# A change to a kernel

A Trainium2 kernel in Tile for eight cores. Each change is traced through the code before it is run; then its result is given, and at the end why.

## The kernel

This version passes the check below.

~~~python
import numpy as np
import ml_dtypes
import concourse.bass as bass
from concourse import mybir
BF = mybir.dt.bfloat16
F32 = mybir.dt.float32
ACT = mybir.ActivationFunctionType
OP = mybir.AluOpType
AX = mybir.AxisListType
ET = mybir.EngineType
SHARD = ("core_a", "core_b", "hbm")
NB, L, D, F, E0, E1 = 4, 128, 128, 512, 4, 8
HD, WR = 42, 84
GROUPS = [(0, 2), (2, 2)]
def input_shard_spec():
    return {"x": (SHARD, None, None), "cond_1024": (SHARD, None)}
def kernel(tc, ins, outs):
    nc = tc.nc
    ins = {k: v[tuple(slice(None) for _ in v.shape)] for k, v in ins.items()}
    out = outs[0][:, :, :]
    V, S, PE, GP, SY = nc.vector, nc.scalar, nc.tensor, nc.gpsimd, nc.sync
    cst = np.zeros((128, 128 + 3), np.float32)
    cst[:, :128] = np.eye(128)
    cst[:HD, 128] = 1.0
    cst[HD:WR, 129] = 1.0
    cst[WR:, 130] = 1.0
    cst_d = nc.inline_tensor(cst.astype(ml_dtypes.bfloat16), name="ident_seg")
    with (
        tc.sbuf_pool(name="wp", bufs=1) as wp,
        tc.sbuf_pool(name="sp", bufs=2) as sp,
        tc.psum_pool(name="pm", bufs=5) as pm,
        tc.psum_pool(name="pa", bufs=2) as pa,
        tc.psum_pool(name="ps", bufs=1) as psm,
        tc.manual_schedule(engines={ET.PE, ET.Activation, ET.DVE, ET.SP, ET.Pool}),
        nc.allow_low_precision(reason="bf16 matmul operands"),
        nc.allow_non_contiguous_dma(reason="small rows"),
    ):
        def mm_tile(shape, dt=F32):
            return pm.tile(shape, dt, name="mm", tag="mm")
        def sm_tile(shape, dt=F32):
            return psm.tile(shape, dt, name="sm", tag="sm")
        def wt(shape, dt, name):
            return wp.tile(shape, dt, name=name)
        xt = wt([128, NB, D], BF, "xt")
        SY.dma_start(out=xt[:], in_=ins["x"].rearrange("b l d -> l b d"))
        cs = wt([128, 131], BF, "cs")
        S.dma_start(out=cs[:], in_=cst_d[:])
        ident, seg = cs[:, 0:128], cs[:, 128:131]
        bTb = wt([128, 6, 4], BF, "bTb")
        rows = wt([25, 128], BF, "rows")
        S.dma_start(out=bTb[:, 4, :], in_=ins["L0_cond_sb1"].rearrange("(p c) -> p c", c=4))
        S.dma_start(out=rows[0:4, :], in_=ins["cond_1024"])
        S.dma_start(out=rows[9:25, :], in_=ins["L1_cond_W_router"].rearrange("e (h d) -> (e h) d", h=2))
        S.dma_start(out=bTb[:, 0:4, :], in_=ins["L0_cond_eb1"].rearrange("e (p c) -> p e c", c=4))
        S.dma_start(out=rows[4:8, :], in_=ins["L0_cond_eb2"])
        S.dma_start(out=rows[8:9, :], in_=ins["L0_cond_sb2"].unsqueeze(0))
        w1a = wt([128, 5, F], BF, "w1a")
        w2a = wt([128, 5, 4, D], BF, "w2a")
        w1 = {e: w1a[:, e, :] for e in range(5)}
        w2 = {e: w2a[:, e] for e in range(5)}
        def load_w1(e, n=1):
            if e == 4:
                SY.dma_start(out=w1a[:, 4, :], in_=ins["L0_cond_sw1"])
            else:
                SY.dma_start(out=w1a[:, e:e + n, :], in_=ins["L0_cond_ew1"][e:e + n].rearrange("e d f -> d e f"))
        def load_w2(e, n=1):
            if e == 4:
                SY.dma_start(out=w2a[:, 4], in_=ins["L0_cond_sw2"].rearrange("(p c) d -> p c d", c=4))
            else:
                SY.dma_start(out=w2a[:, e:e + n], in_=ins["L0_cond_ew2"][e:e + n].rearrange("e (p c) d -> p e c d", c=4))
        gw = wt([128, 3, 4], BF, "gw")
        GP.dma_start(out=gw[:], in_=ins["L0_cond_gate_w"].rearrange("(s d) e -> d s e", s=3))
        tw = wt([128, 8], BF, "tw")
        GP.dma_start(out=tw[:], in_=ins["L0_cond_time_w"])
        gtb = wt([128, 20], BF, "gtb")
        GP.dma_start(out=gtb[:, 0:4], in_=ins["L0_cond_gate_b"].partition_broadcast(128))
        GP.dma_start(out=gtb[:, 4:12], in_=ins["L0_cond_time_b"].partition_broadcast(128))
        wrg = wt([128, 2, 8], BF, "wrg")
        GP.dma_start(out=wrg[:, 0, :], in_=ins["L0_ffn_w_router"])
        GP.dma_start(out=wrg[:, 1, :], in_=ins["L0_ffn_w_gating"])
        GP.dma_start(out=gtb[:, 12:20], in_=ins["L1_cond_router_bias"].partition_broadcast(128))
        GP.dma_start(out=bTb[:, 5, :], in_=ins["L1_ffn_b1"].rearrange("(p c) -> p c", c=4))
        u1 = wt([128, 32], BF, "u1")
        GP.dma_start(out=u1[:], in_=ins["L1_ffn_U1"])
        u2 = wt([128, 4, 32], BF, "u2")
        GP.dma_start(out=u2[:], in_=ins["L1_ffn_U2"].rearrange("(p c) r -> p c r", c=4))
        v2 = wt([32, 128], BF, "v2")
        GP.dma_start(out=v2[:], in_=ins["L1_ffn_V2"])
        v1 = wt([128, F], BF, "v1")
        for j in range(4):
            GP.dma_start(out=v1[32 * j:32 * j + 32, :], in_=ins["L1_ffn_V1"])
        b2b = wt([128, 128], BF, "b2b")
        GP.dma_start(out=b2b[:], in_=ins["L1_ffn_b2"].partition_broadcast(128))
        load_w1(4)
        load_w1(0)
        load_w1(3)
        load_w1(1, 2)
        load_w2(4)
        load_w2(0)
        load_w2(3)
        load_w2(1, 2)
        wga = wt([128, E1, F], BF, "wga")
        wua = wt([128, E1, F], BF, "wua")
        wda = wt([128, E1, 4, D], BF, "wda")
        wg = [wga[:, e, :] for e in range(E1)]
        wu = [wua[:, e, :] for e in range(E1)]
        wd = [wda[:, e] for e in range(E1)]
        def load_g(e):
            SY.dma_start(out=wga[:, e:e + 2, :], in_=ins["L0_ffn_w_gate"][e:e + 2].rearrange("e d f -> d e f"))
        def load_u(e):
            SY.dma_start(out=wua[:, e:e + 2, :], in_=ins["L0_ffn_w_up"][e:e + 2].rearrange("e d f -> d e f"))
        def load_d(e):
            SY.dma_start(out=wda[:, e:e + 2], in_=ins["L0_ffn_w_down"][e:e + 2].rearrange("e (p c) d -> p e c d", c=4))
        rw1 = wt([128, 8, D], BF, "rw1")
        sw13 = wt([128, 2, 4, D], BF, "sw13")
        rw2 = wt([128, 8, 128], BF, "rw2")
        sw2 = wt([128, 2, 256], BF, "sw2")
        load_g(0)
        load_u(0)
        SY.dma_start(out=rw1[:], in_=ins["L1_cond_r_w1"].rearrange("e f d -> (e f) d").rearrange("(p j) d -> p j d", j=8))
        SY.dma_start(out=sw13[:, 0], in_=ins["L1_cond_s_w1"].rearrange("e f d -> (e f) d").rearrange("(p j) d -> p j d", j=4))
        SY.dma_start(out=sw13[:, 1], in_=ins["L1_cond_s_w3"].rearrange("e f d -> (e f) d").rearrange("(p j) d -> p j d", j=4))
        load_d(0)
        load_g(2)
        load_u(2)
        load_d(2)
        SY.dma_start(out=rw2[:], in_=ins["L1_cond_r_w2"].rearrange("e d f -> d e f"))
        SY.dma_start(out=sw2[:], in_=ins["L1_cond_s_w2"].rearrange("e d f -> d e f"))
        for e in (4, 6):
            load_g(e)
            load_u(e)
            load_d(e)
        def ch(w, c):
            return w.rearrange("d (p c) -> d c p", c=4)[:, c, :]
        ones = wt([128, 128], F32, "ones")
        V.memset(ones[:], 1.0)
        warm = wt([128, 1], F32, "warm")
        S.activation(out=warm[:], in_=ones[:, 0:1], func=ACT.Gelu_apprx_tanh)
        xps = mm_tile([128, NB, 128], BF)
        for b in range(NB):
            PE.transpose(xps[:, b, :], xt[:, b, :], ident)
        xT = wt([128, NB, L], BF, "xT")
        V.tensor_copy(out=xT[:, 0:2, :], in_=xps[:, 0:2, :])
        S.activation(out=xT[:, 2:4, :], in_=xps[:, 2:4, :], func=ACT.Copy)
        agg = sm_tile([128, 3, NB])
        for b in range(NB):
            PE.matmul(agg[:, :, b], lhsT=xt[:, b, :], rhs=seg, start=True, stop=True, skip_group_check=True)
        bT = wt([128, 6, 4], F32, "bT")
        V.tensor_copy(out=bT[:, 4, :], in_=bTb[:, 4, :])
        aggs = wt([128, 3, NB], F32, "aggs")
        V.tensor_copy(out=aggs[:], in_=agg[:])
        acc_c = pa.tile([128, NB, L], F32, name="acc", tag="acc")
        hA = {e: wt([128, 4, NB, L], BF, f"hA{e}") for e in range(5)}
        def a_up(e, c):
            lo = HD if e == 2 else 0
            p = mm_tile([128, NB, L - lo])
            PE.matmul(p[:], lhsT=ch(w1[e], c), rhs=xT[:, :, lo:L], start=True, stop=True)
            S.activation(out=hA[e][:, c, :, lo:L], in_=p[:], func=ACT.Gelu_apprx_tanh, bias=bT[:, e, c:c + 1])
        def a_scale(e):
            lo = HD if e == 2 else 0
            for b in range(NB):
                V.tensor_scalar(out=hA[e][:, :, b, lo:L], in0=hA[e][:, :, b, lo:L], scalar1=wbe[:, b, e:e + 1], scalar2=None, op0=OP.mult)
        def a_down(e, c):
            for lo, hi in {1: [(0, HD), (WR, L)], 2: [(HD, L)]}.get(e, [(0, L)]):
                PE.matmul(acc_c[:, :, lo:hi], lhsT=w2[e][:, c, :], rhs=hA[e][:, c, :, lo:hi], start=e == 4 and c == 0,
                          stop=e == 2 and c == 3, skip_group_check=True)
        for c in range(4):
            a_up(4, c)
        rps = sm_tile([128, 25], BF)
        PE.transpose(rps[:, 0:25], rows[:], ident[0:25, 0:25])
        rT = wt([128, 25], F32, "rT")
        V.tensor_copy(out=rT[:], in_=rps[:, 0:25])
        condT, eb2T, sb2T = rT[:, 0:4], rT[:, 4:8], rT[:, 8:9]
        wrx = rT[:, 9:25].rearrange("p (e h) -> p h e", h=2)
        V.tensor_copy(out=bT[:, 0:4, :], in_=bTb[:, 0:4, :])
        th = wt([128, 4], F32, "th")
        S.activation(out=th[:], in_=condT, func=ACT.Tanh, scale=0.5)
        gws = wt([128, 3, 4], F32, "gws")
        V.tensor_scalar(out=gws[:, 0:2, :], in0=gw[:, 1:3, :], scalar1=1.0 / 86, scalar2=None, op0=OP.mult)
        V.tensor_tensor(out=gws[:, 2, :], in0=gws[:, 0, :], in1=gws[:, 1, :], op=OP.add)
        V.scalar_tensor_tensor(out=gws[:], in0=gw[:, 0, :].unsqueeze(1).to_broadcast([128, 3, 4]), scalar=1.0 / 128, in1=gws[:], op0=OP.mult, op1=OP.add)
        prod = wt([128, 64 + 48], F32, "prod")
        V.tensor_tensor(
            out=prod[:, 64:112].rearrange("p (s b e) -> p s b e", s=3, b=4),
            in0=aggs.unsqueeze(3).to_broadcast([128, 3, 4, 4]), in1=gws.unsqueeze(2).to_broadcast([128, 3, 4, 4]), op=OP.mult)
        bpr = wt([128, 48], F32, "bpr")
        V.tensor_scalar(out=bpr[:, 0:32].rearrange("p (b k) -> p b k", k=8), in0=gtb[:, 4:12].unsqueeze(1).to_broadcast([128, 4, 8]),
                        scalar1=1.0 / 128, scalar2=None, op0=OP.mult)
        V.tensor_scalar(out=bpr[:, 32:48].rearrange("p (b k) -> p b k", k=4), in0=gtb[:, 0:4].unsqueeze(1).to_broadcast([128, 4, 4]),
                        scalar1=1.0 / 128, scalar2=None, op0=OP.mult)
        sc = wt([128, 4], F32, "sc")
        V.scalar_tensor_tensor(out=sc[:], in0=th[:], scalar=1.0, in1=condT, op0=OP.add, op1=OP.mult)
        V.scalar_tensor_tensor(
            out=prod[:, 0:32].rearrange("p (b k) -> p b k", k=8),
            in0=sc.unsqueeze(2).to_broadcast([128, 4, 8]), scalar=0.5, in1=tw.unsqueeze(1).to_broadcast([128, 4, 8]), op0=OP.mult, op1=OP.mult)
        a_up(0, 0)
        lps = sm_tile([128, 48])
        PE.matmul(lps[:, 32:48], lhsT=ones[:], rhs=bpr[:, 32:48], start=True, stop=False, skip_group_check=True)
        for s in range(3):
            PE.matmul(lps[:, 32:48], lhsT=ones[:], rhs=prod[:, 64 + 16 * s:80 + 16 * s], start=False, stop=s == 2, skip_group_check=True)
        PE.matmul(lps[:, 0:32], lhsT=ones[:], rhs=bpr[:, 0:32], start=True, stop=False, skip_group_check=True)
        PE.matmul(lps[:, 0:32], lhsT=ones[:], rhs=prod[:, 0:32], start=False, stop=True, skip_group_check=True)
        lg = wt([128, 48], F32, "lg")
        V.tensor_copy(out=lg[:], in_=lps[:])
        md = lg[:, 0:32].rearrange("p (b k) -> p b k", k=8)
        g4 = wt([128, 4, 4], F32, "g4")
        V.scalar_tensor_tensor(out=g4[:], in0=md[:, :, 0:4], scalar=1.0, in1=lg[:, 32:48].rearrange("p (b e) -> p b e", e=4), op0=OP.add, op1=OP.mult)
        V.tensor_tensor(out=g4[:], in0=g4[:], in1=md[:, :, 4:8], op=OP.add)
        for c in range(1, 4):
            a_up(0, c)
        def exp_parts(shape, tag, power):
            t = sp.tile(shape, F32, name=tag + "t", tag=tag + "t")
            r = sp.tile(shape, F32, name=tag + "r", tag=tag + "r")
            def on_act(src):
                S.activation(out=t[:], in_=src, func=ACT.Tanh, scale=0.5 / power)
            def on_dve(dst):
                V.tensor_scalar(out=r[:], in0=t[:], scalar1=-1.0, scalar2=1.0, op0=OP.mult, op1=OP.add)
                V.reciprocal(out=r[:], in_=r[:])
                V.scalar_tensor_tensor(out=r[:], in0=t[:], scalar=1.0, in1=r[:], op0=OP.add, op1=OP.mult)
                k = power
                while k > 1:
                    V.tensor_tensor(out=dst if k == 2 else r[:], in0=r[:], in1=r[:], op=OP.mult)
                    k //= 2
            return on_act, on_dve
        S4 = [128, 4, 4]
        m1 = wt([128, 4], F32, "m1")
        V.tensor_reduce(out=m1[:], in_=g4[:], axis=AX.X, op=OP.max)
        gd = wt(S4, F32, "gd")
        V.tensor_tensor(out=gd[:], in0=g4[:], in1=m1.unsqueeze(2).to_broadcast(S4), op=OP.subtract)
        a_up(3, 0)
        ex_act, ex_dve = exp_parts(S4, "ge", 2)
        ex_act(gd[:])
        a_up(3, 1)
        gq = wt(S4, F32, "gq")
        V.tensor_scalar(out=gq[:], in0=gd[:], scalar1=0.0, scalar2=-3.0e38, op0=OP.is_ge, op1=OP.mult)
        V.tensor_tensor(out=gq[:], in0=gq[:], in1=gd[:], op=OP.add)
        m2 = wt([128, 4], F32, "m2")
        V.tensor_reduce(out=m2[:], in_=gq[:], axis=AX.X, op=OP.max)
        sel = wt(S4, F32, "sel")
        V.tensor_tensor(out=sel[:], in0=gd[:], in1=m2.unsqueeze(2).to_broadcast(S4), op=OP.is_ge)
        ex = wt(S4, F32, "ex")
        ex_dve(ex[:])
        z = wt([128, 2, 4], F32, "z")
        V.tensor_tensor(out=sel[:], in0=sel[:], in1=ex[:], op=OP.mult)
        V.tensor_reduce(out=z[:, 0, :], in_=ex[:], axis=AX.X, op=OP.add)
        V.tensor_reduce(out=z[:, 1, :], in_=sel[:], axis=AX.X, op=OP.add)
        V.scalar_tensor_tensor(out=z[:, 0, :], in0=z[:, 0, :], scalar=1e-8, in1=z[:, 1, :], op0=OP.mult, op1=OP.add)
        V.reciprocal(out=z[:, 0, :], in_=z[:, 0, :])
        wbe = wt(S4, F32, "wbe")
        V.tensor_tensor(out=wbe[:], in0=sel[:], in1=z[:, 0, :].unsqueeze(2).to_broadcast(S4), op=OP.mult)
        a_up(3, 2)
        a_up(3, 3)
        a_scale(0)
        for c in range(4):
            a_up(1, c)
            a_down(4, c)
        a_scale(3)
        for c in range(4):
            a_up(2, c)
            a_down(0, c)
        pb = wt(S4, F32, "pb")
        V.tensor_tensor(out=pb[:], in0=wbe[:], in1=eb2T.unsqueeze(1).to_broadcast(S4), op=OP.mult)
        cb = wt([128, 4, 3], F32, "cb")
        V.tensor_reduce(out=cb[:, :, 2], in_=pb[:], axis=AX.X, op=OP.add)
        V.tensor_scalar(out=cb[:, :, 2], in0=cb[:, :, 2], scalar1=sb2T, scalar2=None, op0=OP.add)
        V.tensor_tensor(out=cb[:, :, 0], in0=cb[:, :, 2], in1=pb[:, :, 2], op=OP.subtract)
        V.tensor_tensor(out=cb[:, :, 1], in0=cb[:, :, 2], in1=pb[:, :, 1], op=OP.subtract)
        a_scale(1)
        wrgf = wt([128, 16], F32, "wrgf")
        V.tensor_copy(out=wrgf[:, 0:8], in_=wrg[:, 0, :])
        V.tensor_scalar(out=wrgf[:, 8:16], in0=wrg[:, 1, :], scalar1=10.0, scalar2=None, op0=OP.mult)
        wrxf = wt([128, 8], F32, "wrxf")
        V.tensor_copy(out=wrxf[:], in_=wrx[:, 0, :])
        V.tensor_copy(out=bT[:, 5, :], in_=bTb[:, 5, :])
        V.tensor_tensor(
            out=prod[:, 32:64].rearrange("p (b k) -> p b k", k=8),
            in0=condT.unsqueeze(2).to_broadcast([128, 4, 8]), in1=wrx[:, 1, :].unsqueeze(1).to_broadcast([128, 4, 8]), op=OP.mult)
        a_scale(2)
        for e in (3, 1, 2):
            for c in range(4):
                a_down(e, c)
        rw1T = wt([128, 8, 16, 8], BF, "rw1T")
        sw13T = wt([128, 2, 4, 32, 4], BF, "sw13T")
        ru = wt([128, 12, 32], BF, "ru")
        u2T = wt([32, 4, 128], BF, "u2T")
        uv = wt([128, 4, 128], BF, "uv")
        def prep_r(i):
            p = mm_tile([128, 4, 128], BF)
            for j in range(4):
                PE.transpose(p[:, j, :], rw1[:, 4 * i + j, :], ident)
            S.activation(out=rw1T.rearrange("d e p j -> d j (e p)")[:, 4 * i:4 * i + 4, :], in_=p[:], func=ACT.Copy)
        def prep_s(i):
            p = mm_tile([128, 4, 128], BF)
            for j in range(4):
                PE.transpose(p[:, j, :], sw13[:, i, j, :], ident)
            S.activation(out=sw13T[:, i].rearrange("d k p j -> d j (k p)"), in_=p[:], func=ACT.Copy)
        def prep_u():
            p = mm_tile([128, 12, 32])
            for e in range(8):
                PE.matmul(p[:, e, :], lhsT=rw2[:, e, :], rhs=u1[:], start=True, stop=True, skip_group_check=True)
            for e in range(4):
                PE.matmul(p[:, 8 + e, :], lhsT=sw2[:, e // 2, 128 * (e % 2):128 * (e % 2) + 128], rhs=u1[:], start=True, stop=True, skip_group_check=True)
            S.activation(out=ru[:, 0:8, :], in_=p[:, 0:8, :], func=ACT.Copy, scale=0.25)
            S.activation(out=ru[:, 8:12, :], in_=p[:, 8:12, :], func=ACT.Copy, scale=0.125)
        def prep_t():
            p = mm_tile([32, 4, 128], BF)
            for c in range(4):
                PE.transpose(p[:, c, :], u2[:, c, :], ident)
            S.activation(out=u2T[:], in_=p[:], func=ACT.Copy)
        def prep_v():
            p = mm_tile([128, 4, 128])
            for c in range(4):
                PE.matmul(p[:, c, :], lhsT=u2T[:, c, :], rhs=v2[:], start=True, stop=True, skip_group_check=True)
            S.activation(out=uv[:], in_=p[:], func=ACT.Copy)
        def rw1c(e):
            return rw1T[:, e].rearrange("d p j -> d (p j)")
        def sw13c(i, k):
            return sw13T[:, i, k].rearrange("d p j -> d (p j)")
        N = 256
        c32 = wt([128, NB, L], F32, "c32")
        cT = wt([128, NB, L], BF, "cT")
        for b0 in (0, 2):
            a = acc_c[:, b0:b0 + 2]
            V.tensor_tensor(
                out=c32[:, b0:b0 + 2, 0:126].rearrange("p b (s l) -> p b s l", s=3),
                in0=a[:, :, 0:126].rearrange("p b (s l) -> p b s l", s=3),
                in1=cb[:, b0:b0 + 2].unsqueeze(3).to_broadcast([128, 2, 3, 42]), op=OP.add)
            V.tensor_tensor(out=c32[:, b0:b0 + 2, 126:128], in0=a[:, :, 126:128], in1=cb[:, b0:b0 + 2, 2:3].to_broadcast([128, 2, 2]), op=OP.add)
            S.activation(out=cT[:, b0:b0 + 2], in_=c32[:, b0:b0 + 2], func=ACT.Copy)
        lp = sm_tile([128, NB * 2, 8])
        for b in range(NB):
            PE.matmul(lp[:, 2 * b:2 * b + 2, :], lhsT=c32[:, b, :], rhs=wrgf[:], start=True, stop=True, skip_group_check=True)
        cTg = [cT[:, 2 * g:2 * g + 2].rearrange("p b l -> p (b l)") for g in range(2)]
        sgs, hs, csc = {}, {}, {}
        def b_gate(i):
            g, e, c0 = i // 16, i % 16 // 2, i % 2 * 2
            p = mm_tile([128, 2, N])
            for j in range(2):
                PE.matmul(p[:, j, :], lhsT=ch(wg[e], c0 + j), rhs=cTg[g], start=True, stop=True, skip_group_check=True)
            sgs[i] = sp.tile([128, 2, N], BF, name="sg", tag="sg", bufs=LEAD + 3)
            S.activation(out=sgs[i][:], in_=p[:], func=ACT.Silu)
        def b_bcast(k, direct):
            g, e = k // 4, k % 4 * 2
            p = mm_tile([128, 2, 2, L])
            for j in range(2):
                for b in range(2):
                    PE.matmul(p[:, j, b, :], lhsT=cw[:, 2 * g + b, e + j:e + j + 1].to_broadcast([128, 128]), rhs=ident, start=True, stop=True, skip_group_check=True)
            t = csc[k] = sp.tile([128, 2, N], BF, name="csc", tag="csc", bufs=3)
            pv = p.rearrange("p e b l -> p e (b l)")
            cv = cTg[g].unsqueeze(1).to_broadcast([128, 2, N])
            if direct:
                V.tensor_tensor(out=t[:], in0=pv, in1=cv, op=OP.mult)
            else:
                s = sp.tile([128, 2, N], BF, name="cwb", tag="cwb")
                S.activation(out=s[:], in_=pv, func=ACT.Copy)
                GP.tensor_tensor(out=t[:], in0=s[:], in1=cv, op=OP.mult)
        def b_up(i):
            e, c0 = i % 16 // 2, i % 2 * 2
            p = mm_tile([128, 2, N])
            for j in range(2):
                PE.matmul(p[:, j, :], lhsT=ch(wu[e], c0 + j), rhs=csc[i // 4][:, e % 2, :], start=True, stop=True, skip_group_check=True)
            hs[i] = sp.tile([128, 2, N], BF, name="hB", tag="hB", bufs=4)
            V.tensor_tensor(out=hs[i][:], in0=p[:], in1=sgs[i][:], op=OP.mult)
        accs = {}
        def b_down(i):
            g, e, c0 = i // 16, i % 16 // 2, i % 2 * 2
            if i % 16 == 0:
                accs[g] = pa.tile([128, N], F32, name="acc", tag="acc")
            for j in range(2):
                PE.matmul(accs[g][:], lhsT=wd[e][:, c0 + j, :], rhs=hs[i][:, j, :], start=i % 16 == 0 and j == 0, stop=i % 16 == 15 and j == 1)
        LEAD = 8
        k = NB * 2
        m = wt([128, k], F32, "rm")
        V.tensor_reduce(out=m[:], in_=lp[:], axis=AX.X, op=OP.max)
        d = wt([128, k, 8], F32, "rd")
        V.tensor_tensor(out=d[:], in0=lp[:], in1=m.unsqueeze(2).to_broadcast([128, k, 8]), op=OP.subtract)
        b_gate(0)
        b_gate(1)
        rx_act, rx_dve = exp_parts([128, k, 8], "rx", 8)
        rx_act(d[:])
        e_ = wt([128, NB, 2, 8], F32, "re")
        rx_dve(e_.rearrange("p b h e -> p (b h) e"))
        p_ = wt([128, NB, 8], F32, "rp")
        V.tensor_tensor(out=p_[:], in0=e_[:, :, 0, :], in1=e_[:, :, 1, :], op=OP.mult)
        z2 = wt([128, NB, 2], F32, "rz")
        V.tensor_reduce(out=z2[:], in_=e_[:], axis=AX.X, op=OP.add)
        s_ = wt([128, NB], F32, "rs")
        V.tensor_reduce(out=s_[:], in_=p_[:], axis=AX.X, op=OP.add)
        q_ = wt([128, NB], F32, "rq")
        V.scalar_tensor_tensor(out=q_[:], in0=z2[:, :, 0], scalar=1e-9, in1=z2[:, :, 1], op0=OP.mult, op1=OP.mult)
        V.tensor_tensor(out=s_[:], in0=s_[:], in1=q_[:], op=OP.add)
        V.reciprocal(out=s_[:], in_=s_[:])
        cw = wt([128, NB, 8], BF, "cw")
        V.tensor_tensor(out=cw[:], in0=p_[:], in1=s_.unsqueeze(2).to_broadcast([128, NB, 8]), op=OP.mult)
        prep_r(0)
        b_gate(2)
        b_gate(3)
        prep_r(1)
        b_gate(4)
        b_gate(5)
        prep_s(0)
        b_gate(6)
        b_gate(7)
        b_bcast(0, True)
        b_bcast(1, True)
        x1, x1b, hr, gates, gdt, PT, hD = {}, {}, {}, {}, {}, {}, {}
        def c_x1(g):
            xv = xT[:, 2 * g:2 * g + 2, :].rearrange("p b l -> p (b l)")
            x1b[g] = wt([128, N], BF, f"x1b{g}")
            V.tensor_tensor(out=x1b[g][:], in0=accs[g][:], in1=xv, op=OP.add)
            x1[g] = wt([128, N], F32, f"x1{g}")
            V.tensor_tensor(out=x1[g][:], in0=accs[g][:], in1=xv, op=OP.add)
            hr[g] = wt([128, 12, N], BF, f"hr{g}")
        def c_route(g):
            shp = [128, 2, 8]
            f = lambda nm, sh=shp: wt(sh, F32, f"{nm}{g}")
            t, q, s, se, mx, mk = f("rt"), f("rqq"), f("rss"), f("rse"), f("rmx"), f("rmk")
            dn, hh, aa = f("rdn", [128, 2]), f("rhh", [128, 2]), f("raa", [128, 2])
            st = {}
            gates[g] = s
            def logits():
                lp = st["lp"] = sm_tile([128, 2, 8])
                for b in range(2):
                    PE.matmul(lp[:, b, :], lhsT=ones[:], rhs=prod[:, 32 + 8 * (2 * g + b):40 + 8 * (2 * g + b)], start=True, stop=False, skip_group_check=True)
                    PE.matmul(lp[:, b, :], lhsT=x1[g][:, b * L:(b + 1) * L], rhs=wrxf[:], start=False, stop=True, skip_group_check=True)
            yield logits
            yield lambda: S.activation(out=t[:], in_=st["lp"][:], func=ACT.Tanh, scale=0.25)
            yield lambda: V.tensor_tensor(out=q[:], in0=t[:], in1=t[:], op=OP.mult)
            yield lambda: V.tensor_scalar(out=q[:], in0=q[:], scalar1=2.0, scalar2=2.0, op0=OP.mult, op1=OP.add)
            yield lambda: V.reciprocal(out=q[:], in_=q[:])
            yield lambda: V.scalar_tensor_tensor(out=q[:], in0=t[:], scalar=1.0, in1=q[:], op0=OP.add, op1=OP.mult)
            yield lambda: V.scalar_tensor_tensor(out=s[:], in0=t[:], scalar=1.0, in1=q[:], op0=OP.add, op1=OP.mult)
            yield lambda: V.tensor_tensor(out=se[:], in0=s[:], in1=gtb[:, 12:20].unsqueeze(1).to_broadcast(shp), op=OP.add)
            for b in range(2):
                yield lambda b=b: V.max(out=mx[:, b, :], in_=se[:, b, :])
            for b in range(2):
                yield lambda b=b: V.scalar_tensor_tensor(out=mk[:, b, :], in0=se[:, b, :], scalar=mx[:, b, 1:2], in1=s[:, b, :], op0=OP.is_ge, op1=OP.mult,
                                                         accum_out=dn[:, b:b + 1])
            yield lambda: V.tensor_scalar(out=hh[:], in0=dn[:], scalar1=1e-9, scalar2=0.5, op0=OP.is_le, op1=OP.mult)
            yield lambda: V.tensor_scalar(out=aa[:], in0=dn[:], scalar1=1e-9, scalar2=None, op0=OP.add)
            yield lambda: V.reciprocal(out=aa[:], in_=aa[:])
            yield lambda: V.scalar_tensor_tensor(out=aa[:], in0=dn[:], scalar=1e-9, in1=aa[:], op0=OP.is_gt, op1=OP.mult)
            for b in range(2):
                yield lambda b=b: V.tensor_scalar(out=s[:, b, :], in0=s[:, b, :], scalar1=aa[:, b:b + 1], scalar2=hh[:, b:b + 1], op0=OP.mult, op1=OP.add)
            for b in range(2):
                yield lambda b=b: V.scalar_tensor_tensor(out=s[:, b, :], in0=se[:, b, :], scalar=mx[:, b, 1:2], in1=s[:, b, :], op0=OP.is_ge, op1=OP.mult)
        def c_shared(g, i, silu):
            a, b = mm_tile([128, 2, N]), mm_tile([128, 2, N])
            for m_, p in ((0, a), (1, b)):
                for j in range(2):
                    PE.matmul(p[:, j, :], lhsT=sw13c(m_, 2 * i + j), rhs=x1b[g][:], start=True, stop=True, skip_group_check=True)
            t = sp.tile([128, 2, N], BF, name="cth", tag="cth")
            o = hr[g][:, 8 + 2 * i:10 + 2 * i, :]
            if silu:
                S.activation(out=t[:], in_=a[:], func=ACT.Silu)
                V.tensor_tensor(out=o, in0=b[:], in1=t[:], op=OP.mult)
            else:
                S.activation(out=t[:], in_=a[:], func=ACT.Tanh, scale=0.5)
                u = sp.tile([128, 2, N], BF, name="cus", tag="cus")
                V.scalar_tensor_tensor(out=u[:], in0=t[:], scalar=1.0, in1=a[:], op0=OP.add, op1=OP.mult)
                V.scalar_tensor_tensor(out=o, in0=b[:], scalar=0.5, in1=u[:], op0=OP.mult, op1=OP.mult)
        def c_routed(g, i):
            p = mm_tile([128, 2, N])
            for j in range(2):
                PE.matmul(p[:, j, :], lhsT=rw1c(2 * i + j), rhs=x1b[g][:], start=True, stop=True, skip_group_check=True)
            S.activation(out=hr[g][:, 2 * i:2 * i + 2, :], in_=p[:], func=ACT.Gelu)
        def c_down(g, b):
            p = mm_tile([128, 12, 32])
            for k in (8, 9, 10, 11, 0, 1, 2, 3, 4, 5, 6, 7):
                PE.matmul(p[:, k, :], lhsT=hr[g][:, k, b * L:(b + 1) * L], rhs=ru[:, k, :], start=True, stop=True, skip_group_check=True)
            t = gdt[g, b] = sp.tile([128, 12, 32], BF, name="gdt", tag="gdt", bufs=4)
            S.activation(out=t[:, 8:12, :], in_=p[:, 8:12, :], func=ACT.Copy)
            V.tensor_tensor(out=t[:, 0:8, :], in0=p[:, 0:8, :], in1=gates[g][:, b, :].unsqueeze(2).to_broadcast([128, 8, 32]), op=OP.mult)
        def c_turn(g):
            p = mm_tile([128, N])
            for b in range(2):
                for k, q in enumerate((2, 0, 1)):
                    PE.matmul(p[:, b * L:(b + 1) * L], lhsT=gdt[g, b][:, 4 * q:4 * q + 4, :].rearrange("p e r -> p (e r)"), rhs=ident,
                              start=k == 0, stop=k == 2, skip_group_check=True)
            PT[g] = wt([128, N], BF, f"PT{g}")
            V.tensor_copy(out=PT[g][:], in_=p[:])
        def d_hidden(g, c):
            p = mm_tile([128, N])
            PE.matmul(p[:], lhsT=ch(v1, c), rhs=PT[g][:], start=True, stop=True)
            if c == 0:
                hD[g] = wt([128, 4, N], BF, f"hD{g}")
            S.activation(out=hD[g][:, c, :], in_=p[:], func=ACT.Gelu_apprx_tanh, bias=bT[:, 5, c:c + 1])
        o = {}
        def d_out(g):
            p = mm_tile([128, 2, 128])
            two = lambda a, j: a.rearrange("p (t j) -> p j t", j=2)[:, j, :]
            for j in range(2):
                PE.matmul(p[:, j, :], lhsT=two(x1b[g], j), rhs=ident, start=True, stop=False, skip_group_check=True)
                for c in range(4):
                    PE.matmul(p[:, j, :], lhsT=two(hD[g][:, c, :], j), rhs=uv[:, c, :], start=False, stop=c == 3, skip_group_check=True)
            o[g] = wt([128, 2, 128], BF, f"o{g}")
            V.tensor_tensor(out=o[g][:], in0=p[:], in1=b2b.unsqueeze(1).to_broadcast([128, 2, 128]), op=OP.add)
        side = {}
        def at(i, *fs):
            side.setdefault(i, []).extend(fs)
        at(2, lambda: prep_s(1))
        at(4, prep_u)
        at(6, prep_t)
        at(8, prep_v)
        for i in range(32):
            if i + LEAD < 32:
                b_gate(i + LEAD)
            if i % 4 == 1 and 2 <= i // 4 + 2 < 8:
                b_bcast(i // 4 + 2, False)
            b_up(i)
            if i >= 2:
                b_down(i - 2)
            if i == 18:
                c_x1(0)
                route0 = list(c_route(0))
                step = 0
            if i >= 19:
                n = 2 if i < 22 else 2
                for fn in route0[step:step + n]:
                    fn()
                step += n
            if i == 20:
                c_shared(0, 0, True)
            if i == 22:
                c_shared(0, 1, True)
            if i in (24, 25, 26, 27):
                c_routed(0, i - 24)
            for fn in side.get(i, []):
                fn()
        b_down(30)
        b_down(31)
        for fn in route0[step:]:
            fn()
        c_x1(1)
        c_down(0, 0)
        c_down(0, 1)
        c_shared(1, 0, False)
        c_shared(1, 1, False)
        route1 = list(c_route(1))
        for fn in route1:
            fn()
        c_turn(0)
        for i in range(4):
            c_routed(1, i)
        for c in range(4):
            d_hidden(0, c)
        for b in range(2):
            c_down(1, b)
        d_out(0)
        c_turn(1)
        for c in range(4):
            d_hidden(1, c)
        d_out(1)
        ev = [wt([128, 8, 2 * 128], BF, f"ev{g}") for g in range(2)]
        with tc.collective(replica_groups=[list(range(8))], shared_outs=[ev[0][:], ev[1][:]], sems=2) as cc:
            inc = [cc.remote_dma_broadcast_einops(ev[g][:], o[g].rearrange("p j d -> p (j d)"), remote_sem=cc.sems[g], repeat="R p f -> S p R f") for g in range(2)]
            for g in range(2):
                cc.wait_inc(cc.sems[g], inc[g], acquire=[ev[g][:]])
        ov = out.rearrange("(r b) l d -> r (b l) d", b=NB)
        for g in range(2):
            SY.dma_start(out=ov[:, 256 * g:256 * g + 256, :].rearrange("r (p j) d -> p r (j d)", j=2), in_=ev[g][:])
~~~

## The check

Each version is built for the chip and then run in the instruction-level simulator with its race detector on. The run must end, and the outputs must be finite and agree with the reference within bounds. A version can fail by a data race, a semaphore race, a deadlock, NaN or inf, wrong values, a read of memory that it has not written, or a refusal by the build. The simulator fills memory that was never written with NaN and refuses most reads of bytes that still belong to an earlier tile. Tile gives a tile its slot at its first write; tiles of one tag take their slots in the order in which the code first writes them, while other ready work may be reordered; a deadlock over slots is found when the kernel is built.

## Change 1, to the kernel above

~~~diff
--- before.py
+++ after.py
@@ -46,14 +46,15 @@
         cs = wt([128, 131], BF, "cs")
         S.dma_start(out=cs[:], in_=cst_d[:])
         ident, seg = cs[:, 0:128], cs[:, 128:131]
-        bTb = wt([128, 6, 4], BF, "bTb")
-        rows = wt([25, 128], BF, "rows")
-        S.dma_start(out=bTb[:, 4, :], in_=ins["L0_cond_sb1"].rearrange("(p c) -> p c", c=4))
-        S.dma_start(out=rows[0:4, :], in_=ins["cond_1024"])
-        S.dma_start(out=rows[9:25, :], in_=ins["L1_cond_W_router"].rearrange("e (h d) -> (e h) d", h=2))
-        S.dma_start(out=bTb[:, 0:4, :], in_=ins["L0_cond_eb1"].rearrange("e (p c) -> p e c", c=4))
-        S.dma_start(out=rows[4:8, :], in_=ins["L0_cond_eb2"])
-        S.dma_start(out=rows[8:9, :], in_=ins["L0_cond_sb2"].unsqueeze(0))
+        ones = wt([128, 128], F32, "ones")
+        V.memset(ones[:], 1.0)
+        warm = wt([128, 1], F32, "warm")
+        S.activation(out=warm[:], in_=ones[:, 0:1], func=ACT.Gelu_apprx_tanh)
+        bTb = wt([128, 5, 4], BF, "bTb")
+        bT = wt([128, 5, 4], F32, "bT")
+        colb = wt([128, 9], BF, "colb")
+        condT = colb[:, 0:4]
+        rows = wt([16, 128], BF, "rows")
         w1a = wt([128, 5, F], BF, "w1a")
         w2a = wt([128, 5, 4, D], BF, "w2a")
         w1 = {e: w1a[:, e, :] for e in range(5)}
@@ -68,6 +69,16 @@
                 SY.dma_start(out=w2a[:, 4], in_=ins["L0_cond_sw2"].rearrange("(p c) d -> p c d", c=4))
             else:
                 SY.dma_start(out=w2a[:, e:e + n], in_=ins["L0_cond_ew2"][e:e + n].rearrange("e (p c) d -> p e c d", c=4))
+        load_w1(0)
+        SY.dma_start(out=bTb[:, 0:4, :], in_=ins["L0_cond_eb1"].rearrange("e (p c) -> p e c", c=4))
+        SY.dma_start(out=colb[:, 0:4], in_=ins["cond_1024"].rearrange("b d -> d b"))
+        load_w1(3)
+        load_w1(1, 2)
+        load_w1(4)
+        load_w2(0)
+        load_w2(3)
+        load_w2(1, 2)
+        load_w2(4)
         gw = wt([128, 3, 4], BF, "gw")
         GP.dma_start(out=gw[:], in_=ins["L0_cond_gate_w"].rearrange("(s d) e -> d s e", s=3))
         tw = wt([128, 8], BF, "tw")
@@ -75,11 +86,14 @@
         gtb = wt([128, 20], BF, "gtb")
         GP.dma_start(out=gtb[:, 0:4], in_=ins["L0_cond_gate_b"].partition_broadcast(128))
         GP.dma_start(out=gtb[:, 4:12], in_=ins["L0_cond_time_b"].partition_broadcast(128))
+        GP.dma_start(out=bTb[:, 4, :], in_=ins["L0_cond_sb1"].rearrange("(p c) -> p c", c=4))
+        GP.dma_start(out=colb[:, 4:8], in_=ins["L0_cond_eb2"].rearrange("b d -> d b"))
+        GP.dma_start(out=colb[:, 8:9], in_=ins["L0_cond_sb2"].unsqueeze(1))
         wrg = wt([128, 2, 8], BF, "wrg")
         GP.dma_start(out=wrg[:, 0, :], in_=ins["L0_ffn_w_router"])
         GP.dma_start(out=wrg[:, 1, :], in_=ins["L0_ffn_w_gating"])
+        GP.dma_start(out=rows[:], in_=ins["L1_cond_W_router"].rearrange("e (h d) -> (e h) d", h=2))
         GP.dma_start(out=gtb[:, 12:20], in_=ins["L1_cond_router_bias"].partition_broadcast(128))
-        GP.dma_start(out=bTb[:, 5, :], in_=ins["L1_ffn_b1"].rearrange("(p c) -> p c", c=4))
         u1 = wt([128, 32], BF, "u1")
         GP.dma_start(out=u1[:], in_=ins["L1_ffn_U1"])
         u2 = wt([128, 4, 32], BF, "u2")
@@ -91,14 +105,13 @@
             GP.dma_start(out=v1[32 * j:32 * j + 32, :], in_=ins["L1_ffn_V1"])
         b2b = wt([128, 128], BF, "b2b")
         GP.dma_start(out=b2b[:], in_=ins["L1_ffn_b2"].partition_broadcast(128))
-        load_w1(4)
-        load_w1(0)
-        load_w1(3)
-        load_w1(1, 2)
-        load_w2(4)
-        load_w2(0)
-        load_w2(3)
-        load_w2(1, 2)
+        bz = wt([128, 2, 128], BF, "bz")
+        V.memset(bz[:], 0.0)
+        pick = wt([128, 2, 256], BF, "pick")
+        V.memset(pick[:], 0.0)
+        for j in range(2):
+            V.memset(pick[32 * j:32 * j + 1, j, :], 1.0)
+            GP.dma_start(out=bz[32 * j:32 * j + 1], in_=ins["L1_ffn_b1"].rearrange("(p k j) -> j k p", k=2, j=2)[j:j + 1])
         wga = wt([128, E1, F], BF, "wga")
         wua = wt([128, E1, F], BF, "wua")
         wda = wt([128, E1, 4, D], BF, "wda")
@@ -132,10 +145,6 @@
             load_d(e)
         def ch(w, c):
             return w.rearrange("d (p c) -> d c p", c=4)[:, c, :]
-        ones = wt([128, 128], F32, "ones")
-        V.memset(ones[:], 1.0)
-        warm = wt([128, 1], F32, "warm")
-        S.activation(out=warm[:], in_=ones[:, 0:1], func=ACT.Gelu_apprx_tanh)
         xps = mm_tile([128, NB, 128], BF)
         for b in range(NB):
             PE.transpose(xps[:, b, :], xt[:, b, :], ident)
@@ -145,8 +154,7 @@
         agg = sm_tile([128, 3, NB])
         for b in range(NB):
             PE.matmul(agg[:, :, b], lhsT=xt[:, b, :], rhs=seg, start=True, stop=True, skip_group_check=True)
-        bT = wt([128, 6, 4], F32, "bT")
-        V.tensor_copy(out=bT[:, 4, :], in_=bTb[:, 4, :])
+        V.tensor_copy(out=bT[:, 0:4, :], in_=bTb[:, 0:4, :])
         aggs = wt([128, 3, NB], F32, "aggs")
         V.tensor_copy(out=aggs[:], in_=agg[:])
         acc_c = pa.tile([128, NB, L], F32, name="acc", tag="acc")
@@ -162,19 +170,14 @@
                 V.tensor_scalar(out=hA[e][:, :, b, lo:L], in0=hA[e][:, :, b, lo:L], scalar1=wbe[:, b, e:e + 1], scalar2=None, op0=OP.mult)
         def a_down(e, c):
             for lo, hi in {1: [(0, HD), (WR, L)], 2: [(HD, L)]}.get(e, [(0, L)]):
-                PE.matmul(acc_c[:, :, lo:hi], lhsT=w2[e][:, c, :], rhs=hA[e][:, c, :, lo:hi], start=e == 4 and c == 0,
-                          stop=e == 2 and c == 3, skip_group_check=True)
-        for c in range(4):
-            a_up(4, c)
-        rps = sm_tile([128, 25], BF)
-        PE.transpose(rps[:, 0:25], rows[:], ident[0:25, 0:25])
-        rT = wt([128, 25], F32, "rT")
-        V.tensor_copy(out=rT[:], in_=rps[:, 0:25])
-        condT, eb2T, sb2T = rT[:, 0:4], rT[:, 4:8], rT[:, 8:9]
-        wrx = rT[:, 9:25].rearrange("p (e h) -> p h e", h=2)
-        V.tensor_copy(out=bT[:, 0:4, :], in_=bTb[:, 0:4, :])
+                PE.matmul(acc_c[:, :, lo:hi], lhsT=w2[e][:, c, :], rhs=hA[e][:, c, :, lo:hi], start=e == 0 and c == 0,
+                          stop=e == 4 and c == 3, skip_group_check=True)
+        for c in range(2):
+            a_up(0, c)
         th = wt([128, 4], F32, "th")
         S.activation(out=th[:], in_=condT, func=ACT.Tanh, scale=0.5)
+        for c in range(2, 4):
+            a_up(0, c)
         gws = wt([128, 3, 4], F32, "gws")
         V.tensor_scalar(out=gws[:, 0:2, :], in0=gw[:, 1:3, :], scalar1=1.0 / 86, scalar2=None, op0=OP.mult)
         V.tensor_tensor(out=gws[:, 2, :], in0=gws[:, 0, :], in1=gws[:, 1, :], op=OP.add)
@@ -193,7 +196,8 @@
         V.scalar_tensor_tensor(
             out=prod[:, 0:32].rearrange("p (b k) -> p b k", k=8),
             in0=sc.unsqueeze(2).to_broadcast([128, 4, 8]), scalar=0.5, in1=tw.unsqueeze(1).to_broadcast([128, 4, 8]), op0=OP.mult, op1=OP.mult)
-        a_up(0, 0)
+        for c in range(2):
+            a_up(3, c)
         lps = sm_tile([128, 48])
         PE.matmul(lps[:, 32:48], lhsT=ones[:], rhs=bpr[:, 32:48], start=True, stop=False, skip_group_check=True)
         for s in range(3):
@@ -206,8 +210,7 @@
         g4 = wt([128, 4, 4], F32, "g4")
         V.scalar_tensor_tensor(out=g4[:], in0=md[:, :, 0:4], scalar=1.0, in1=lg[:, 32:48].rearrange("p (b e) -> p b e", e=4), op0=OP.add, op1=OP.mult)
         V.tensor_tensor(out=g4[:], in0=g4[:], in1=md[:, :, 4:8], op=OP.add)
-        for c in range(1, 4):
-            a_up(0, c)
+        a_up(3, 2)
         def exp_parts(shape, tag, power):
             t = sp.tile(shape, F32, name=tag + "t", tag=tag + "t")
             r = sp.tile(shape, F32, name=tag + "r", tag=tag + "r")
@@ -227,10 +230,10 @@
         V.tensor_reduce(out=m1[:], in_=g4[:], axis=AX.X, op=OP.max)
         gd = wt(S4, F32, "gd")
         V.tensor_tensor(out=gd[:], in0=g4[:], in1=m1.unsqueeze(2).to_broadcast(S4), op=OP.subtract)
-        a_up(3, 0)
+        a_up(3, 3)
         ex_act, ex_dve = exp_parts(S4, "ge", 2)
         ex_act(gd[:])
-        a_up(3, 1)
+        a_up(1, 0)
         gq = wt(S4, F32, "gq")
         V.tensor_scalar(out=gq[:], in0=gd[:], scalar1=0.0, scalar2=-3.0e38, op0=OP.is_ge, op1=OP.mult)
         V.tensor_tensor(out=gq[:], in0=gq[:], in1=gd[:], op=OP.add)
@@ -248,35 +251,42 @@
         V.reciprocal(out=z[:, 0, :], in_=z[:, 0, :])
         wbe = wt(S4, F32, "wbe")
         V.tensor_tensor(out=wbe[:], in0=sel[:], in1=z[:, 0, :].unsqueeze(2).to_broadcast(S4), op=OP.mult)
-        a_up(3, 2)
-        a_up(3, 3)
         a_scale(0)
-        for c in range(4):
+        for c in range(1, 4):
             a_up(1, c)
-            a_down(4, c)
         a_scale(3)
+        rps = sm_tile([128, 16], BF)
+        PE.transpose(rps[:], rows[:], ident[0:16, 0:16])
+        rT = wt([128, 16], F32, "rT")
+        V.tensor_copy(out=rT[:], in_=rps[:])
+        wrx = rT.rearrange("p (e h) -> p h e", h=2)
+        V.tensor_copy(out=bT[:, 4, :], in_=bTb[:, 4, :])
         for c in range(4):
             a_up(2, c)
             a_down(0, c)
+        a_scale(1)
+        eb2T, sb2T = colb[:, 4:8], colb[:, 8:9]
         pb = wt(S4, F32, "pb")
         V.tensor_tensor(out=pb[:], in0=wbe[:], in1=eb2T.unsqueeze(1).to_broadcast(S4), op=OP.mult)
+        wrgf = wt([128, 16], F32, "wrgf")
+        V.tensor_copy(out=wrgf[:, 0:8], in_=wrg[:, 0, :])
         cb = wt([128, 4, 3], F32, "cb")
         V.tensor_reduce(out=cb[:, :, 2], in_=pb[:], axis=AX.X, op=OP.add)
-        V.tensor_scalar(out=cb[:, :, 2], in0=cb[:, :, 2], scalar1=sb2T, scalar2=None, op0=OP.add)
+        V.tensor_scalar(out=wrgf[:, 8:16], in0=wrg[:, 1, :], scalar1=10.0, scalar2=None, op0=OP.mult)
+        V.tensor_tensor(out=cb[:, :, 2], in0=cb[:, :, 2], in1=sb2T.to_broadcast([128, 4]), op=OP.add)
+        wrxf = wt([128, 8], F32, "wrxf")
+        V.tensor_copy(out=wrxf[:], in_=wrx[:, 0, :])
         V.tensor_tensor(out=cb[:, :, 0], in0=cb[:, :, 2], in1=pb[:, :, 2], op=OP.subtract)
         V.tensor_tensor(out=cb[:, :, 1], in0=cb[:, :, 2], in1=pb[:, :, 1], op=OP.subtract)
-        a_scale(1)
-        wrgf = wt([128, 16], F32, "wrgf")
-        V.tensor_copy(out=wrgf[:, 0:8], in_=wrg[:, 0, :])
-        V.tensor_scalar(out=wrgf[:, 8:16], in0=wrg[:, 1, :], scalar1=10.0, scalar2=None, op0=OP.mult)
-        wrxf = wt([128, 8], F32, "wrxf")
-        V.tensor_copy(out=wrxf[:], in_=wrx[:, 0, :])
-        V.tensor_copy(out=bT[:, 5, :], in_=bTb[:, 5, :])
+        a_scale(2)
+        for c in range(4):
+            a_up(4, c)
+            a_down(3, c)
         V.tensor_tensor(
             out=prod[:, 32:64].rearrange("p (b k) -> p b k", k=8),
             in0=condT.unsqueeze(2).to_broadcast([128, 4, 8]), in1=wrx[:, 1, :].unsqueeze(1).to_broadcast([128, 4, 8]), op=OP.mult)
-        a_scale(2)
-        for e in (3, 1, 2):
+        S.activation(out=warm[:], in_=ones[:, 0:1], func=ACT.Silu)
+        for e in (1, 2, 4):
             for c in range(4):
                 a_down(e, c)
         rw1T = wt([128, 8, 16, 8], BF, "rw1T")
@@ -326,7 +336,7 @@
                 in0=a[:, :, 0:126].rearrange("p b (s l) -> p b s l", s=3),
                 in1=cb[:, b0:b0 + 2].unsqueeze(3).to_broadcast([128, 2, 3, 42]), op=OP.add)
             V.tensor_tensor(out=c32[:, b0:b0 + 2, 126:128], in0=a[:, :, 126:128], in1=cb[:, b0:b0 + 2, 2:3].to_broadcast([128, 2, 2]), op=OP.add)
-            S.activation(out=cT[:, b0:b0 + 2], in_=c32[:, b0:b0 + 2], func=ACT.Copy)
+            V.tensor_copy(out=cT[:, b0:b0 + 2], in_=c32[:, b0:b0 + 2])
         lp = sm_tile([128, NB * 2, 8])
         for b in range(NB):
             PE.matmul(lp[:, 2 * b:2 * b + 2, :], lhsT=c32[:, b, :], rhs=wrgf[:], start=True, stop=True, skip_group_check=True)
@@ -406,44 +416,48 @@
         x1, x1b, hr, gates, gdt, PT, hD = {}, {}, {}, {}, {}, {}, {}
         def c_x1(g):
             xv = xT[:, 2 * g:2 * g + 2, :].rearrange("p b l -> p (b l)")
-            x1b[g] = wt([128, N], BF, f"x1b{g}")
-            V.tensor_tensor(out=x1b[g][:], in0=accs[g][:], in1=xv, op=OP.add)
             x1[g] = wt([128, N], F32, f"x1{g}")
             V.tensor_tensor(out=x1[g][:], in0=accs[g][:], in1=xv, op=OP.add)
+            x1b[g] = wt([128, N], BF, f"x1b{g}")
+            S.activation(out=x1b[g][:], in_=x1[g][:], func=ACT.Copy)
             hr[g] = wt([128, 12, N], BF, f"hr{g}")
         def c_route(g):
             shp = [128, 2, 8]
             f = lambda nm, sh=shp: wt(sh, F32, f"{nm}{g}")
-            t, q, s, se, mx, mk = f("rt"), f("rqq"), f("rss"), f("rse"), f("rmx"), f("rmk")
+            t, u, q, s, se, mx, mk = f("rt"), f("ruu"), f("rqq"), f("rss"), f("rse"), f("rmx"), f("rmk")
             dn, hh, aa = f("rdn", [128, 2]), f("rhh", [128, 2]), f("raa", [128, 2])
             st = {}
             gates[g] = s
+            def cond_part():
+                lp = st["lp"] = sm_tile([128, 2, 8])
+                PE.matmul(lp.rearrange("p b e -> p (b e)"), lhsT=ones[:], rhs=prod[:, 32 + 16 * g:48 + 16 * g], start=True, stop=False, skip_group_check=True)
             def logits():
-                lp = st["lp"] = sm_tile([128, 2, 8])
+                lp = st["lp"]
                 for b in range(2):
-                    PE.matmul(lp[:, b, :], lhsT=ones[:], rhs=prod[:, 32 + 8 * (2 * g + b):40 + 8 * (2 * g + b)], start=True, stop=False, skip_group_check=True)
                     PE.matmul(lp[:, b, :], lhsT=x1[g][:, b * L:(b + 1) * L], rhs=wrxf[:], start=False, stop=True, skip_group_check=True)
+            yield cond_part
             yield logits
-            yield lambda: S.activation(out=t[:], in_=st["lp"][:], func=ACT.Tanh, scale=0.25)
+            def tanh():
+                S.activation(out=t[:], in_=st["lp"][:], func=ACT.Tanh, scale=0.25)
+                S.activation(out=u[:], in_=t[:], func=ACT.Square, bias=1.0)
+            yield tanh
             yield lambda: V.tensor_tensor(out=q[:], in0=t[:], in1=t[:], op=OP.mult)
             yield lambda: V.tensor_scalar(out=q[:], in0=q[:], scalar1=2.0, scalar2=2.0, op0=OP.mult, op1=OP.add)
             yield lambda: V.reciprocal(out=q[:], in_=q[:])
-            yield lambda: V.scalar_tensor_tensor(out=q[:], in0=t[:], scalar=1.0, in1=q[:], op0=OP.add, op1=OP.mult)
-            yield lambda: V.scalar_tensor_tensor(out=s[:], in0=t[:], scalar=1.0, in1=q[:], op0=OP.add, op1=OP.mult)
+            yield lambda: V.tensor_tensor(out=s[:], in0=u[:], in1=q[:], op=OP.mult)
             yield lambda: V.tensor_tensor(out=se[:], in0=s[:], in1=gtb[:, 12:20].unsqueeze(1).to_broadcast(shp), op=OP.add)
             for b in range(2):
                 yield lambda b=b: V.max(out=mx[:, b, :], in_=se[:, b, :])
             for b in range(2):
                 yield lambda b=b: V.scalar_tensor_tensor(out=mk[:, b, :], in0=se[:, b, :], scalar=mx[:, b, 1:2], in1=s[:, b, :], op0=OP.is_ge, op1=OP.mult,
                                                          accum_out=dn[:, b:b + 1])
-            yield lambda: V.tensor_scalar(out=hh[:], in0=dn[:], scalar1=1e-9, scalar2=0.5, op0=OP.is_le, op1=OP.mult)
-            yield lambda: V.tensor_scalar(out=aa[:], in0=dn[:], scalar1=1e-9, scalar2=None, op0=OP.add)
+            yield lambda: V.tensor_scalar(out=hh[:], in0=dn[:], scalar1=1e-9, scalar2=1e30, op0=OP.is_le, op1=OP.mult)
+            yield lambda: V.tensor_tensor(out=q[:], in0=se[:], in1=mx[:, :, 1:2].to_broadcast(shp), op=OP.is_ge)
+            yield lambda: V.scalar_tensor_tensor(out=aa[:], in0=dn[:], scalar=1e-9, in1=hh[:], op0=OP.add, op1=OP.add)
+            yield lambda: V.scalar_tensor_tensor(out=q[:], in0=q[:], scalar=0.5e-30, in1=hh.unsqueeze(2).to_broadcast(shp), op0=OP.mult, op1=OP.mult)
             yield lambda: V.reciprocal(out=aa[:], in_=aa[:])
-            yield lambda: V.scalar_tensor_tensor(out=aa[:], in0=dn[:], scalar=1e-9, in1=aa[:], op0=OP.is_gt, op1=OP.mult)
             for b in range(2):
-                yield lambda b=b: V.tensor_scalar(out=s[:, b, :], in0=s[:, b, :], scalar1=aa[:, b:b + 1], scalar2=hh[:, b:b + 1], op0=OP.mult, op1=OP.add)
-            for b in range(2):
-                yield lambda b=b: V.scalar_tensor_tensor(out=s[:, b, :], in0=se[:, b, :], scalar=mx[:, b, 1:2], in1=s[:, b, :], op0=OP.is_ge, op1=OP.mult)
+                yield lambda b=b: V.scalar_tensor_tensor(out=s[:, b, :], in0=mk[:, b, :], scalar=aa[:, b:b + 1], in1=q[:, b, :], op0=OP.mult, op1=OP.add)
         def c_shared(g, i, silu):
             a, b = mm_tile([128, 2, N]), mm_tile([128, 2, N])
             for m_, p in ((0, a), (1, b)):
@@ -479,12 +493,18 @@
                               start=k == 0, stop=k == 2, skip_group_check=True)
             PT[g] = wt([128, N], BF, f"PT{g}")
             V.tensor_copy(out=PT[g][:], in_=p[:])
-        def d_hidden(g, c):
-            p = mm_tile([128, N])
-            PE.matmul(p[:], lhsT=ch(v1, c), rhs=PT[g][:], start=True, stop=True)
-            if c == 0:
+        zp = {}
+        def d_bias(g):
+            for k in range(2):
+                zp[g, k] = mm_tile([128, 2, N])
+                PE.matmul(zp[g, k][:], lhsT=bz[:, k, :], rhs=pick[:], start=True, stop=False, skip_group_check=True)
+        def d_hidden(g, k):
+            p = zp[g, k]
+            for j in range(2):
+                PE.matmul(p[:, j, :], lhsT=ch(v1, 2 * k + j), rhs=PT[g][:], start=False, stop=j == 1, skip_group_check=True)
+            if k == 0:
                 hD[g] = wt([128, 4, N], BF, f"hD{g}")
-            S.activation(out=hD[g][:, c, :], in_=p[:], func=ACT.Gelu_apprx_tanh, bias=bT[:, 5, c:c + 1])
+            S.activation(out=hD[g][:, 2 * k:2 * k + 2, :], in_=p[:], func=ACT.Gelu_apprx_tanh)
         o = {}
         def d_out(g):
             p = mm_tile([128, 2, 128])
@@ -502,54 +522,54 @@
         at(4, prep_u)
         at(6, prep_t)
         at(8, prep_v)
+        at(18, lambda: c_x1(0))
+        at(20, lambda: c_shared(0, 0, True))
+        at(21, lambda: c_shared(0, 1, True))
+        for i in range(4):
+            at(24 + i, lambda i=i: c_routed(0, i))
+        route0 = list(c_route(0))
+        at(19, route0[0])
+        for i in range(9):
+            at(20 + i, *route0[2 * i + 1:2 * i + 3])
+        at(29, lambda: c_down(0, 0), lambda: c_down(0, 1), lambda: d_bias(0))
+        at(30, lambda: c_turn(0))
+        at(31, lambda: d_hidden(0, 0))
         for i in range(32):
             if i + LEAD < 32:
                 b_gate(i + LEAD)
-            if i % 4 == 1 and 2 <= i // 4 + 2 < 8:
+            if i % 4 == 1 and i // 4 + 2 < 8:
                 b_bcast(i // 4 + 2, False)
             b_up(i)
             if i >= 2:
                 b_down(i - 2)
-            if i == 18:
-                c_x1(0)
-                route0 = list(c_route(0))
-                step = 0
-            if i >= 19:
-                n = 2 if i < 22 else 2
-                for fn in route0[step:step + n]:
-                    fn()
-                step += n
-            if i == 20:
-                c_shared(0, 0, True)
-            if i == 22:
-                c_shared(0, 1, True)
-            if i in (24, 25, 26, 27):
-                c_routed(0, i - 24)
             for fn in side.get(i, []):
                 fn()
         b_down(30)
+        d_hidden(0, 1)
+        S.activation(out=warm[:], in_=ones[:, 0:1], func=ACT.Silu)
+        route1 = list(c_route(1))
+        route1[0]()
         b_down(31)
-        for fn in route0[step:]:
+        c_x1(1)
+        for fn in route1[1:3]:
             fn()
-        c_x1(1)
-        c_down(0, 0)
-        c_down(0, 1)
-        c_shared(1, 0, False)
-        c_shared(1, 1, False)
-        route1 = list(c_route(1))
-        for fn in route1:
+        c_shared(1, 0, True)
+        for fn in route1[3:8]:
             fn()
-        c_turn(0)
+        c_shared(1, 1, True)
+        S.activation(out=warm[:], in_=ones[:, 0:1], func=ACT.Gelu)
+        for fn in route1[8:]:
+            fn()
         for i in range(4):
             c_routed(1, i)
-        for c in range(4):
-            d_hidden(0, c)
+        d_out(0)
+        S.activation(out=warm[:], in_=ones[:, 0:1], func=ACT.Gelu_apprx_tanh)
+        d_bias(1)
         for b in range(2):
             c_down(1, b)
-        d_out(0)
         c_turn(1)
-        for c in range(4):
-            d_hidden(1, c)
+        for k in range(2):
+            d_hidden(1, k)
         d_out(1)
         ev = [wt([128, 8, 2 * 128], BF, f"ev{g}") for g in range(2)]
         with tc.collective(replica_groups=[list(range(8))], shared_outs=[ev[0][:], ev[1][:]], sems=2) as cc:
~~~

### Trace

1. The hunks in order.
 - Preamble: `ones`, `warm` and their memset/activation move up; `bTb`/`bT` shrink to [128,5,4]; `colb` [128,9] BF replaces nine rows of `rows`, now [16,128].
 - Loads: `load_w1`/`load_w2` reordered on SY; `eb1` and cond go to SY, other bias rows to GP.
 - New `bz` [128,2,128] and `pick` [128,2,256], memset plus row DMAs.
 - Phase A: expert 0 opens `acc_c`, expert 4 closes it; the `rps` transpose moves later; `sb2T` becomes a broadcast tensor operand; a Silu warm is added.
 - `cT` is copied on V.
 - `c_x1`, `c_route`: x1b from x1 by ACT; `cond_part`, `ruu`, new mask algebra.
 - `d_bias`/`d_hidden`: pairs of chunks in two held "mm" banks.
 - Loop: side work placed by `at`; the tail is reordered.

2. Are the new loads legal and complete? `colb[:, 0:4]` takes cond [4,128] as "b d -> d b", giving [128,4]; `colb[:, 4:8]` takes eb2 likewise; `colb[:, 8:9]` takes sb2 as [128,1]. All nine columns have a writer. Inputs moved to SY (cond, eb1) were already plain HWDGE loads into BF tiles, so no cast appears on SY. Element-strided sources sit inside `nc.allow_non_contiguous_dma`. `bTb` columns 0:4 and 4 both have loads, and column 5 no longer has a reader.

3. `bz` and `pick`. `"(p k j) -> j k p"` with k=2, j=2 gives source index 4p+2k+j, the bias of chunk c=2k+j at p. Row j goes to partition 32j: partitions 0 and 32, legal quadrant starts. The memset precedes the DMA on the same tile, a write-after-write that Tile's tracking orders. All other partitions are 0.0, so the K=128 product meets no NaN. Output [m, j, n] = bz[32j,k,m]·1.0, the wanted bias for all 256 columns. The rhs has 2·256=512 columns and the output is one 2 KiB bank.

4. Does `d_hidden` accumulate onto the bias? `d_bias` issues `start=True` over all 512 columns, clearing and setting the bank's bits; the j=0 and j=1 matmuls then use `start=False` on 256 columns each and add. By the Trainium skill's PSUM page a write without `first_mm` adds where the bit is set. `stop=j == 1` leaves j=0 without a stop, but the skill says `last_mm` has no observable effect, and the group check is skipped. `ch(v1, 2*k+j)` pairs with bias chunk 2k+j, and `hD[:, 2k:2k+2]` receives them in order. This holds.

5. Can two held zp banks starve the five "mm" slots? Order of first writes near the end: i=29: b_up(29), c_down(0,0), c_down(0,1), zp00, zp01; i=30: b_up(30), c_turn(0); i=31: b_up(31). Worst case by rotation: b_up(30) takes b_up(29)'s slot, c_turn takes c_down(0,0)'s, b_up(31) takes c_down(0,1)'s; all their readers are issued earlier. Then `d_hidden(0, 0)` frees zp00 and `d_hidden(0, 1)` frees zp01 before `c_shared(1, 0, True)` needs two. Second time: zp10, zp11, c_down, c_down, c_turn make exactly five; d_out(1) comes after both d_hidden calls. No cycle.

6. Phase A arithmetic. a_up calls: expert 0 c0..3; expert 3 c0,1, then 2, then 3; expert 1 c0, then 1..3; expert 2 c0..3; expert 4 c0..3. Each once. `a_scale(0)` and `a_scale(3)` follow `wbe` and their a_ups; `a_scale(1)` and `a_scale(2)` follow theirs; each precedes its a_down. Does the opening matmul cover the bank? `a_down(0, 0)` uses [(0, L)], all 512 columns with start. Experts 3, 1, 2, 4 then add, with expert 4 c=3 last. Experts 1 and 2 keep their column limits. `bT[:, 0:4]` is copied before `a_up(0, 0)`, `bT[:, 4]` before `a_up(4, 0)`.

7. The single "sm" slot: agg, lps, rps, lp, lp of route0, lp of route1. aggs copy precedes lps in program order, `lg` copy precedes rps, rT copy precedes lp, and V readers of lp precede i=19. Route1's `cond_part` comes after route0's tanh at i=20. The producers of each reader lie earlier on PE, so no wait is circular.

8. Route list count: cond_part, logits, tanh (3); q, q, reciprocal (6); s, se (8); max ×2 (10); mk ×2 (12); hh, q, aa, q, reciprocal (17); s ×2 (19). `at(19, route0[0])`, then i=0 gives [1:3] at 20, i=4 gives [9:11] at 24, i=8 gives [17:19] at 28. All 19 are placed, before c_down at 29. Route1 uses [0], [1:3], [3:8], [8:], also complete. c_x1(0) at 18 follows b_down(15) at 17.

9. Route values. `cond_part` writes all 16 columns from prod[32+16g : 48+16g], the same b-major layout as before; logits add with `start=False`. u=(t+1)² and s=u/(2+2t²), the old s. With dn normal: hh=0, q=0, s=mk/(dn+1e-9). With dn tiny: hh=1e30, mask·0.5e-30·1e30=0.5, mk·1e-30 vanishes; the old result. 1e30 fits fp32, and 1e-30 is normal. No inf.

10. Is `ACT.Square, bias=1.0` accepted? ScalarE documents Square and an immediate bias; how the builder stores the constant 1.0 is not shown. This is the residual build question.

11. Other operands: condT and eb2T in BF mix with fp32 on V, which converts streams. `sb2T.to_broadcast([128, 4])` is [128,1] widened. `x1b` is rounded once from fp32 x1, as before. `prod[:, 32:64]` uses wrx after rT is copied. The warm writes are never read, and the table set each later function needs is placed by the compiler.

12. Space: `bz` 512 B, `pick` 1024 B, small tiles; three bulk weight tiles at 8 KiB each and 20 KiB for hA leave wide room. PSUM stays 5+2+1=8 banks.

13. Weighing: no fault follows from the printed lines. The riskiest new access is the held zp bank seeded by `d_bias` and finished two steps later; `start=False` after a full-bank `start=True`, with `d_hidden(0, 1)` ahead of the next mm pair, closes it. The immediate bias of 1.0 is the remaining doubt. The forecast is a pass.

Verdict before the run: it passes the check (chance of passing: 80 in 100).

### Result

The version passed the check.

## Why change 1 passed

A near version read memory that it had not written, or went out of bounds:

~~~text
concourse.bass_interp.WorkerFailure: Worker process crashed during simulation: 1 (exit code 1), 2 (exit code 1), 3 (exit code 1), 4 (exit code 1), 5 (exit code 1), 6 (exit code 1), 7 (exit code 1), 8 (exit code 1)
Worker 1 raised RuntimeError: Attempt to read data for sbuf tensor hr1_1067 (id: 179) accessed memory that's uninitialized
(The other workers' errors are in this exception's `raised`, and on stderr.)
~~~

From that version to this one:

~~~diff
--- before.py
+++ after.py
@@ -429,9 +429,12 @@
             st = {}
             gates[g] = s
+            def cond_part():
+                lp = st["lp"] = sm_tile([128, 2, 8])
+                PE.matmul(lp.rearrange("p b e -> p (b e)"), lhsT=ones[:], rhs=prod[:, 32 + 16 * g:48 + 16 * g], start=True, stop=False, skip_group_check=True)
             def logits():
-                lp = st["lp"] = sm_tile([128, 2, 8])
+                lp = st["lp"]
                 for b in range(2):
-                    PE.matmul(lp[:, b, :], lhsT=ones[:], rhs=prod[:, 32 + 8 * (2 * g + b):40 + 8 * (2 * g + b)], start=True, stop=False, skip_group_check=True)
                     PE.matmul(lp[:, b, :], lhsT=x1[g][:, b * L:(b + 1) * L], rhs=wrxf[:], start=False, stop=True, skip_group_check=True)
+            yield cond_part
             yield logits
             def tanh():
@@ -526,6 +529,7 @@
             at(24 + i, lambda i=i: c_routed(0, i))
         route0 = list(c_route(0))
+        at(19, route0[0])
         for i in range(9):
-            at(20 + i, *route0[2 * i:2 * i + 2])
+            at(20 + i, *route0[2 * i + 1:2 * i + 3])
         at(29, lambda: c_down(0, 0), lambda: c_down(0, 1), lambda: d_bias(0))
         at(30, lambda: c_turn(0))
@@ -543,17 +547,21 @@
         b_down(30)
         d_hidden(0, 1)
-        S.activation(out=warm[:], in_=ones[:, 0:1], func=ACT.Gelu)
+        S.activation(out=warm[:], in_=ones[:, 0:1], func=ACT.Silu)
+        route1 = list(c_route(1))
+        route1[0]()
         b_down(31)
         c_x1(1)
-        route1 = list(c_route(1))
-        assert len(route0) == 18
-        for fn in route1[:2]:
+        for fn in route1[1:3]:
             fn()
-        c_shared(1, 0, False)
-        for fn in route1[2:]:
+        c_shared(1, 0, True)
+        for fn in route1[3:8]:
             fn()
-        d_out(0)
+        c_shared(1, 1, True)
+        S.activation(out=warm[:], in_=ones[:, 0:1], func=ACT.Gelu)
+        for fn in route1[8:]:
+            fn()
         for i in range(4):
             c_routed(1, i)
+        d_out(0)
         S.activation(out=warm[:], in_=ones[:, 0:1], func=ACT.Gelu_apprx_tanh)
         d_bias(1)
~~~

The easiest place to break was the rebuilt tail for group 1, where the work is a hand-written list of calls. `hr1` has 12 slots. `c_routed(1, i)` writes `2 * i:2 * i + 2`, so four calls fill 0 to 7. `c_shared` writes `8 + 2 * i:10 + 2 * i`, so its two calls fill 8 and 9, then 10 and 11. `c_down(1, b)` reads all 12, in the order `(8, 9, 10, 11, 0, ...`.

The near version calls only `c_shared(1, 0, False)` in its printed tail and runs the rest of `route1` directly after, so nothing writes slots 10 and 11. Its message names `hr1_1067`, which fits the tile named `f"hr{g}"` with g = 1. The message does not name the reader; it is likely the `c_down` matmul at k = 10. The line that keeps this version right is `c_shared(1, 1, True)`. The rule is the check's own: a version can fail by a read of memory that it has not written.

The other new risks close in the code. The 19 `route0` entries are all placed by i = 28, `d_bias` opens its whole bank with `start=True` before `d_hidden` adds, and both held `zp` banks of group 0 are read before `c_shared(1, 0, True)` needs two "mm" slots. The pass is a simulator result; a chip run is not run.

The trace in hindsight. The forecast was right. Steps 4, 5 and 8 decided it: the seeded bank, the five "mm" slots and the 19 route entries all recount correctly. The trace left out the real near miss: it never counted the writers of the 12 slots of `hr1`, though step 6 made such a count for `a_up`. Step 5 names `c_shared(1, 0, True)` only as a slot user, and `c_shared(1, 1, True)` is not mentioned. The result settles step 10's open doubt for the build and simulator: `bias=1.0` on `ACT.Square` is accepted. That doubt rested on unseen builder behaviour.

To carry over. When a change rewrites a hand-ordered tail of helper calls, list for each tile the slots every call writes and compare them with all the slots the consumer reads; here slots 10 and 11 of `hr1` depend on one call.
